# A change to a kernel

A Trainium2 kernel in raw Bass. Each change is traced through the code before it is run; then its result is given, and at the end why.

## The inputs

From the reference program:

~~~python
kernel_name = 'mk_conv_seq_d2_conv_nhwc512_r4_d6e3ec'
~~~

The reference program's inputs, by name, type and shape:

~~~text
x: float32 [8, 32, 32, 128]
L0_conv_ln_scale: float32 [128]
L0_conv_ln_bias: float32 [128]
L0_conv_w_qkv: float32 [128, 384]
L0_conv_b_qkv: float32 [384]
L0_conv_w_out: float32 [128, 128]
L0_conv_b_out: float32 [128]
L1_conv_Win: float32 [128, 128]
L1_conv_b_in: float32 [128]
L1_conv_Wq: float32 [128, 128]
L1_conv_Wk: float32 [128, 128]
L1_conv_Wv: float32 [128, 128]
L1_conv_g1: float32 [128]
L1_conv_be1: float32 [128]
L1_conv_g2: float32 [128]
L1_conv_be2: float32 [128]
L1_conv_Wf1: float32 [128, 256]
L1_conv_bf1: float32 [256]
L1_conv_Wf2: float32 [256, 128]
L1_conv_bf2: float32 [128]
L1_conv_Wout: float32 [128, 128]
L1_conv_bout: float32 [128]
~~~

## The kernel

This version passes the check below. Parts that the changes do not touch are left out, as marked.

~~~python
# ... lines 1 to 5 stand in the diff
T = SIDE * SIDE
TILES = T // P
HALF = 512
HEADS, HD = 8, 16
PAIRS = HEADS // 2
PARTS = 3
ROWS1 = PARTS * 2 * HD
MROW = PARTS * HD
STEPS = PAIRS * TILES
POOL = 4
GRID = SIDE // POOL
POS = GRID * GRID
TOPK = 16
FF = 2 * C
SCALE = HD ** -0.5
SAFE_SQUARES = 60 / SCALE * 2 / 1.02
# ... lines 22 to 61 stand in the diff
    fp32, f32r, bf16, i32 = mybir.dt.float32, mybir.dt.float32r, mybir.dt.bfloat16, mybir.dt.int32
    ALU = mybir.AluOpType
    ACT = mybir.ActivationFunctionType
    AX = mybir.AxisListType
# ... lines 66 to 69 left out
    with ExitStack() as ctx:
        def sb(name, shape, dt=fp32):
            return ctx.enter_context(nc.sbuf_tensor(name, shape, dt))
        def sem(name):
            return ctx.enter_context(nc.semaphore(name))
        wqkv_s, wo_s, win_s = sb("wqkv_s", [P, 3 * C]), sb("wo_s", [P, C]), sb("win_s", [P, C])
        wq1_s, wkv1_s, wf1_s = sb("wq1_s", [P, C]), sb("wkv1_s", [P, 2 * C]), sb("wf1_s", [P, FF])
        wk3 = sb("wk3", [P, PAIRS, PARTS, 2 * HD])
        wf2_s, wout_s = sb("wf2_s", [P, 2, C]), sb("wout_s", [P, C])
        cols = sb("cols", [P, 12])
        LNS, LNB, BQ, BK, G1, BE1, G2, BE2, BO, BF2 = (cols[:, i:i + 1] for i in (0, 1, 2, 3, 4, 5, 6, 7, 10, 11))
# ... lines 81 to 84 left out
        w2o = sb("w2o", [P, 2, C])
# ... lines 86 to 92 left out
        X, xn = sb("X", [P, TILES, C]), sb("xn", [P, TILES, C])
        xhT, xnT = sb("xhT", [P, T]), sb("xnT", [P, T])
        squares, head_mask_b = sb("squares", [P, 2, T], bf16), sb("head_mask_b", [P, 32], bf16)
        peak, prow, flag = sb("peak", [P, 1]), sb("prow", [1, 256]), sb("flag", [1, 1], i32)
        st0, ln0 = sb("st0", [P, TILES, 6]), [sb(f"ln0_{i}", [P, 8, TILES]) for i in range(2)]
        tokx_new, tokx = sb("tokx_new", [P, TILES, C]), sb("tokx", [P, TILES, C])
# ... lines 99 to 107 left out
        tok, tT, q1T = sb("tok", [P, TILES, C]), sb("tT", [P, T]), sb("q1T", [P, T])
        hT, that = sb("hT", [P, 2, T]), sb("that", [P, TILES, C])
        st1, ln1 = sb("st1", [P, TILES, 6]), sb("ln1", [P, 8, TILES])
# ... lines 111 to 123 left out
        E2T = hT[:, 1, :]
        Qt = q1h[:, 0:HALF].rearrange("p (j q) -> p j q", j=PAIRS)
        tok2T, tok2 = Y[:, :, :].rearrange("p t c -> p (t c)"), E2[:, :, :].rearrange("p (t g) k -> p t (g k)", t=TILES)
        k_ones = Y[0:1, :, :].rearrange("o t c -> o (t c)")
        S = ctx.enter_context(nc.psum_tensor("S", [P, 2, T], fp32))
        O = ctx.enter_context(nc.psum_tensor("O", [P, HALF], fp32))
        A = ctx.enter_context(nc.psum_tensor("A", [P, HALF], fp32))
        BC = [ctx.enter_context(nc.psum_tensor(f"BC{i}", [P, HALF], fp32)) for i in range(2)]
# ... lines 132 to 143 left out
        b_filled = [sem("b_filled"), sem("c_filled")]
        b_drained = [sem("b_drained"), sem("c_drained")]
        ln0_ready, xn_ready, that_ready = sem("ln0_ready"), sem("xn_ready"), sem("that_ready")
        before_done = sem("before_done")
        att_done = sem("att_done")
        after_done = sem("after_done")
# ... lines 150 to 153 left out
        stack_in = [sem(f"stack_in{j}") for j in range(PAIRS)]
# ... lines 155 to 173 left out
        def b_after(n, k):
            return b_turn_of[n, k] + 1
# ... lines 176 to 181 left out
        def wait_for_flag(eng, n):
            if n == 0:
                eng.wait_ge(first_dve, FIRST_FLAG)
            else:
                eng.wait_ge(a_drained, a_after(n, "flag", 0))
        block = ctx.enter_context(nc.Block())
        @block.sync
        def _(sp):
            def load_x(n):
                if n > 0:
                    sp.wait_ge(xn_ready, n)
                sp.dma_start(X[:, :, :], x_v[n]).then_inc(x_in, 16)
            def stack(n, j):
                if n > 0:
                    sp.wait_ge(scores_ready, 2 * STEPS * (n - 1) + 2 * TILES * (j + 1))
# ... lines 197 to 223 left out
            def stack1(n):
                for part, q in enumerate((q1h, q1h, q1l)):
                    if part == 0:
                        for h in range(2):
                            sp.wait_ge(b_drained[h], b_after(n, K_Q1 + h))
# ... lines 229 to 234 left out
            def attn_out(n, j):
                if j == 0 and n > 0:
                    for h in range(2):
                        sp.wait_ge(b_drained[h], b_after(n - 1, K_TOK + h))
                sp.wait_ge(on_ready, PAIRS * n + j + 1)
# ... lines 240 to 243 left out
            def store(n):
                for h in range(2):
                    sp.wait_ge(b_drained[h], b_after(n, K_OUT + h))
# ... lines 247 to 249 left out
            for group, loads in (
# ... lines 251 to 255 left out
                for dst, src in loads:
                    sp.dma_start(dst, src).then_inc(group, 16)
# ... lines 258 to 268 left out
            for dst, src in ((wq1_s[:, :], Wq), (wkv1_s[:, 0:C], Wk), (wkv1_s[:, C:2 * C], Wv), (wf1_s[:, :], Wf1),
# ... lines 270 to 272 left out
                sp.dma_start(dst, src).then_inc(weights_in, 16)
# ... lines 274 to 303 left out
            sp.wait_ge(out_done, 2 * 16 * IMAGES)
        @block.gpsimd
        def _(pool):
# ... lines 307 to 309 left out
            def step(n, ins):
                ins.then_inc(consts, 1)
                pool.wait_ge(consts, n)
# ... lines 313 to 327 left out
            def normalise(n):
                wait(ln0_ready, n + 1)
                if n == 1:
                    wait(first_filled, 2)
                else:
                    wait(a_filled, a_after(n - 1, "xn", 1))
                ln = ln0[n % 2]
                for t in range(TILES):
                    ins = pool.tensor_scalar(xn[:, t, :], X[:, t, :], ln[:, 0, t:t + 1], ln[:, 1, t:t + 1],
                                             ALU.subtract, ALU.mult)
                ins.then_inc(xn_ready, 1)
            def place_v(n, j):
                if n == 0:
                    wait(first_dve, 6)
                else:
                    wait(a_drained, a_after(n, "v", 1))
                    wait(pv_done, STEPS * (n - 1) + TILES * (j + 1))
# ... lines 345 to 347 left out
            def means_share(n):
                wait(fold_added, 3)
                wait(ln0_ready, n + 1)
                if n > 0:
                    wait(tokx_moved, n)
                for t in range(TILES):
                    ins = pool.tensor_scalar(tokx_new[:, t, :], win_sum[:, :], ln0[n % 2][:, 0, t:t + 1], None, ALU.mult)
                ins.then_inc(means_ready, 1)
            def square(n):
                wait(a_drained, a_after(n, "k", 1))
                for i, part in enumerate((qh, kh)):
                    ins = pool.tensor_tensor(squares[:, i, :], part[:, :].bitcast(fp32), part[:, :].bitcast(fp32), ALU.mult)
                ins.then_inc(squares_ready, 1)
            def q1_rest(n):
                for h in range(2):
                    wait(b_drained[h], b_after(n, K_Q1 + h))
# ... lines 364 to 369 left out
            def image(n):
                if n > 0:
                    place_v(n, 3)
                    wait(b_drained[1], b_after(n - 1, K_TOK + 1))
                    wait(a_drained, a_after(n, "tokx", 1))
# ... lines 375 to 386 left out
                if n + 2 < IMAGES:
                    normalise(n + 2)
                if n + 1 < IMAGES:
                    for j in range(3):
                        place_v(n + 1, j)
            for n in range(IMAGES):
                image(n)
            q1_rest(IMAGES - 1)
        @block.tensor
        def _(pe):
            def b_turn(n, k):
                if b_turn_of[n, k] > 0:
                    pe.wait_ge(b_drained[k % 2], b_turn_of[n, k])
                return BC[k % 2], b_filled[k % 2]
            def b_ready(n, k):
                pe.wait_ge(b_drained[k % 2], b_after(n, k))
            def a_turn(n, use, i):
                if a_turn_of[n, use, i] > 0:
                    pe.wait_ge(a_drained, a_turn_of[n, use, i])
            def sums_of_squares(bank, filled):
                for i in range(2):
                    for h in range(2):
                        r = 32 * (2 * i + h)
                        mm = pe.matmul(bank[r:r + 32, :], head_mask_b[:, :], squares[:, i, h * HALF:(h + 1) * HALF],
# ... lines 411 to 418 stand in the diff
                        mm = pe.transpose(A[:, t * P:(t + 1) * P], xn[:, 4 * h + t, :], ident[:, :])
                    mm.then_inc(a_filled, 1)
                if s in AT_Q + AT_K:
                    c, h = (0, AT_Q.index(s)) if s in AT_Q else (C, AT_K.index(s))
                    a_turn(n, "k" if c else "q", h)
                    pe.matmul(A[:, :], wqkv_s[:, c:c + C], half(xnT, h), start=True, stop=True).then_inc(a_filled, 1)
                if s in AT_V:
                    a_turn(n, "v", AT_V.index(s))
                    by_token(A, a_filled, [(xnT, wqkv_s[:, 2 * C:3 * C])], AT_V.index(s))
                if s in AT_TOKX:
                    a_turn(n, "tokx", AT_TOKX.index(s))
                    by_token(A, a_filled, [(xhT, win_s[:, :])], AT_TOKX.index(s))
                if s == AT_BOUND:
                    pe.wait_ge(squares_ready, n)
                    a_turn(n, "bound", 0)
                    sums_of_squares(A, a_filled)
                if s == AT_FLAG:
                    a_turn(n, "flag", 0)
                    pe.transpose(A[0:1, 0:P], peak[:, :], ident[:, :]).then_inc(a_filled, 1)
            def row_maxima(n):
                for j in range(PAIRS):
                    pe.wait_ge(stack_in[j], 32 + 16 * STACK_DMAS * (n + 1))
                if n > 0:
                    pe.wait_ge(probs_ready, 2 * STEPS * n)
                pe.sem_inc(pe_passed, 1)
                with pe.Fori(0, TILES) as t:
                    pe.wait_ge(tile_copied, TILES * n + t + 1)
                    for h in range(HEADS):
                        pe.wait_ge(max_drained, MAX_TILES * n + HEADS * t + h + 1)
                        r = 64 * (h % 2)
                        for c in range(2):
                            mm = pe.matmul(S[:, h % 2, c * HALF:(c + 1) * HALF], Qt[r:r + MROW, h // 2, :],
                                           Ks[r:r + MROW, h // 2, c * HALF:(c + 1) * HALF], start=True, stop=True)
                        mm.then_inc(max_filled, 1)
# ... lines 453 to 457 left out
            def scores(n, s, c):
# ... lines 459 to 464 left out
                for a in range(2):
                    head = slice(64 * a, 64 * a + MROW + 1)
                    mm = pe.matmul(S[:, c, a * HALF:(a + 1) * HALF], Ks[head, j, kb * P:(kb + 1) * P],
                                   Qs[head, j, c * HALF:(c + 1) * HALF], start=True, stop=True)
                mm.then_inc(scores_ready, 1)
            def weighted(n, s):
                j, kb = s // TILES, s % TILES
                pe.wait_ge(probs_ready, 2 * STEPS * n + 2 * s + 2)
                if kb == 0:
                    pe.wait_ge(va_ready, PAIRS * n + j + 1)
                    if n > 0 or j > 0:
                        pe.wait_ge(o_turned, PAIRS * n + j)
                for a in range(2):
                    for c in range(2):
                        r = 32 * (2 * a + c)
                        mm = pe.matmul(O[r:r + 32, :], Va[:, kb, 2 * j + a, :], Pr[:, (STEPS * n + s) % 3, c, a * HALF:(a + 1) * HALF],
                                       start=(kb == 0), stop=(kb == TILES - 1))
                mm.then_inc(pv_done, 1)
            def turn4(bank, filled, src, h):
                for t in range(4):
                    mm = pe.transpose(bank[:, t * P:(t + 1) * P], src[:, 4 * h + t, :], ident[:, :])
                mm.then_inc(filled, 1)
            def by_token(bank, filled, pairs, h):
                for t in range(4):
                    c = (4 * h + t) * P
                    for i, (lhs, w) in enumerate(pairs):
                        mm = pe.matmul(bank[:, t * P:(t + 1) * P], lhs[:, c:c + P], w, start=(i == 0),
# ... lines 492 to 512 stand in the diff
                        mm = pe.matmul(bank[0:ROWS1, j * POS:(j + 1) * POS], wk3[:, j, :, :].rearrange("p a b -> p (a b)"),
                                       pooled[:, :], start=True, stop=True)
                    mm.then_inc(filled, 1)
# ... lines 516 to 522 stand in the diff
                        pe.wait_ge(q1_stacked, 16 * STACK1_DMAS * (n + 1))
                    for h in range(2):
# ... lines 525 to 588 stand in the diff
            pe.wait_ge(consts, 2)
            for _ in range(WAKE):
                pe.matmul(FIRST[4][:, 0:P], ident[:, :], ident[:, :], start=True, stop=True)
            for h in range(2):
                pe.wait_ge(xn_ready if h else half_xn, 1)
                turn4(FIRST[6 + h], first_filled, xn, h)
# ... lines 595 to 601 left out
            pe.transpose(BC[0][:, 0:P], wo_s[:, :], ident[:, :])
            pe.transpose(BC[0][:, P:2 * P], wf2_s[:, 0, :], ident[:, :])
            pe.transpose(BC[0][:, 2 * P:3 * P], wf2_s[:, 1, :], ident[:, :]).then_inc(folded, 1)
# ... lines 605 to 607 left out
            pe.matmul(BC[1][:, 0:C], wT[:, 0, :], win_s[:, :], start=True, stop=True)
            pe.matmul(BC[1][:, C:2 * C], wT[:, 1, :], wout_s[:, :], start=True, stop=True)
            pe.matmul(BC[1][:, 2 * C:3 * C], wT[:, 2, :], wout_s[:, :], start=True, stop=True).then_inc(folded, 1)
            pe.matmul(BC[0][:, 0:C], vecB[:, 0, :], win_s[:, :], start=True, stop=True)
            pe.matmul(BC[0][:, C:2 * C], vecB[:, 1, :], wout_s[:, :], start=True, stop=True)
            pe.wait_ge(vsetup, 1)
            pe.matmul(BC[0][:, 2 * C:3 * C], all_ones[:, :], win_s[:, :], start=True, stop=True).then_inc(folded, 1)
# ... lines 615 to 623 left out
            def image(n):
                wait_for_flag(pe, n)
                pe.sem_inc(pe_passed, 1)
                with pe.If(pe.value_load(flag[0:1, 0:1], min_val=0, max_val=HEADS) > 0):
# ... lines 628 to 631 left out
                for s in range(STEPS):
# ... lines 633 to 637 left out
                    if n > 0:
                        before_tasks(n, STEPS + s)
                    if n + 1 < IMAGES:
                        before_tasks(n + 1, s)
                    if n > 1:
                        after_tasks(n - 2, STEPS + s)
                    if n > 0:
                        after_tasks(n - 1, s)
                weighted(n, STEPS - 2)
                weighted(n, STEPS - 1)
            image(0)
            pe.wait_ge(weights_in, 16 * WEIGHT_DMAS)
            pe.wait_ge(first_dve, FIRST_DVE)
            for n in range(1, IMAGES):
                image(n)
            for s in range(AFTER_END):
                for _ in range(WARM.get(s, 0)):
                    for a in range(2):
                        head = slice(64 * a, 64 * a + MROW + 1)
                        pe.matmul(S[:, 0, a * HALF:(a + 1) * HALF], Ks[head, 0, 0:P], Qs[head, 0, 0:HALF], start=True, stop=True)
                after_tasks(IMAGES - 2, STEPS + s)
                after_tasks(IMAGES - 1, s)
        @block.scalar
        def _(act):
            def drain_b(n, k):
                act.wait_ge(b_filled[k % 2], b_after(n, k))
                return BC[k % 2], b_drained[k % 2]
            def exps(n, s, c):
                g = STEPS * n + s
                act.wait_ge(scores_ready, 2 * g + c + 1)
                if c == 0 and g > 2:
# ... lines 669 to 705 stand in the diff
                        act.activation(hT[:, f, :], hT[:, f, :], ACT.Gelu).then_inc(gelu_ready, 1)
            act.wait_ge(fold_in, 16 * FOLD_DMAS)
# ... lines 708 to 720 left out
            act.activation(wT[:, :, :].rearrange("p a c -> p (a c)"), BC[0][:, 0:3 * P], ACT.Copy).then_inc(fold_copied, 1)
            for i, part in enumerate((qh, kh)):
                if i == 1:
                    act.wait_ge(folded, 2)
                    act.activation(wow[:, :], BC[1][:, 0:C], ACT.Copy)
                    act.activation(w2o[:, :, :].rearrange("p a c -> p (a c)"), BC[1][:, C:3 * C], ACT.Copy).then_inc(fold_copied, 1)
# ... lines 727 to 729 left out
            def image(n):
                for s in range(STEPS):
                    exps(n, s, 0)
                    exps(n, s, 1)
                    if n + 1 < IMAGES:
                        before_tasks(n + 1, s)
                    if n > 1:
                        after_tasks(n - 2, STEPS + s)
                    if n > 0:
                        after_tasks(n - 1, s)
            image(0)
            act.wait_ge(weights_in, 16 * WEIGHT_DMAS)
            for n in range(1, IMAGES):
                image(n)
            for s in range(AFTER_END):
                after_tasks(IMAGES - 2, STEPS + s)
                after_tasks(IMAGES - 1, s)
        @block.vector
        def _(dve):
            def step(own, ins):
                ins.then_inc(own[0], 1)
                own[2] += 1
                dve.wait_ge(own[0], own[1] + own[2])
            def drain_a(n, use, i):
                dve.wait_ge(a_filled, a_after(n, use, i))
# ... lines 755 to 764 stand in the diff
                dve.tensor_tensor(v, v_e, v_o, ALU.add)
                step(own, dve.tensor_tensor(d, m_e, m_o, ALU.subtract))
                dve.tensor_scalar(mean, mean, 0.5, None, ALU.mult)
                dve.tensor_scalar(v, v, 1.0 / C, eps, ALU.mult, ALU.add)
                step(own, dve.scalar_tensor_tensor(out=w, in0=d, scalar=0.25, in1=d, op0=ALU.mult, op1=ALU.mult))
                step(own, dve.tensor_tensor(v, v, w, ALU.add))
                dve.tensor_scalar(w, v, -0.5, None, ALU.mult)
                step(own, dve.tensor_scalar(y.bitcast(i32), v.bitcast(i32), -0.5, RSQRT_MAGIC, ALU.mult, ALU.add))
                for k in range(3):
                    step(own, dve.tensor_tensor(g, y, y, ALU.mult))
                    step(own, dve.tensor_tensor(d, g, w, ALU.mult))
                    ins = dve.scalar_tensor_tensor(out=y, in0=d, scalar=1.5, in1=y, op0=ALU.add, op1=ALU.mult)
                    if k < 2:
                        step(own, ins)
                if deviation:
                    step(own, ins)
                    ins = dve.tensor_tensor(ln[:, 6, :], v, y, ALU.mult)
                ins.then_inc(ready, 1)
            def drain_tokx(bank, ln, h):
                for i in range(4):
                    t = 4 * h + i
                    ins = dve.scalar_tensor_tensor(out=tokx_new[:, t, :], in0=bank[:, i * C:(i + 1) * C],
                                                   scalar=ln[:, 6, t:t + 1], in1=tokx_new[:, t, :], op0=ALU.mult, op1=ALU.add)
                return ins
# ... lines 789 to 796 left out
            def bound(own, row):
# ... lines 798 to 803 left out
                return dve.tensor_scalar(flag[:, :], prow[:, 224:225], SAFE_SQUARES, None, ALU.is_gt)
            def before_tasks(n, s):
                if s in AT_Q + AT_K:
                    h = AT_Q.index(s) if s in AT_Q else AT_K.index(s)
                    if s == AT_Q[0]:
                        for j in range(PAIRS):
                            dve.wait_ge(stack_in[j], 32 + 16 * STACK_DMAS * n)
                    drain_a(n, "k" if s in AT_K else "q", h)
                    drain_qk(own_before, A[:, :], s in AT_K, h).then_inc(a_drained, 1)
                if s in AT_V:
                    dve.wait_ge(va_ready, PAIRS * n)
                    drain_a(n, "v", AT_V.index(s))
                    drain_v(A, AT_V.index(s)).then_inc(a_drained, 1)
                if s in AT_TOKX:
                    h = AT_TOKX.index(s)
                    dve.wait_ge(means_ready, n + 1)
                    drain_a(n, "tokx", h)
                    drain_tokx(A, ln0[n % 2], h).then_inc(a_drained, 1)
                if s == AT_BOUND:
                    drain_a(n, "bound", 0)
                    dve.tensor_reduce(peak[:, :], A[:, :], AX.X, ALU.max).then_inc(a_drained, 1)
                if s == AT_FLAG:
                    dve.wait_ge(mrow_in, 16 * HEADS * n)
                    drain_a(n, "flag", 0)
# ... lines 828 to 834 stand in the diff
                dve.sem_inc(dve_passed, 1)
                with dve.Fori(0, TILES) as t:
                    dve.wait_ge(max_filled, MAX_TILES * n + HEADS * t + 1)
                    for a in range(2):
                        head = slice(64 * a, 64 * a + MROW)
                        ins = dve.tensor_copy(Qt[head, :, :], Qs[head, :, bass.ds(t * P, P)].bitcast(fp32))
                    ins.then_inc(tile_copied, 1)
                    for h in range(HEADS):
                        dve.wait_ge(max_filled, MAX_TILES * n + HEADS * t + h + 2)
                        dve.tensor_reduce(mx[:, bass.ds(h * TILES + t, 1)], S[:, h % 2, :], AX.X, ALU.max)\
# ... lines 845 to 847 left out
            def divide_o(n, j):
                own = own_attention
                if n > 0 or j > 0:
                    dve.wait_ge(on_ready, PAIRS * n + j)
                dve.wait_ge(pv_done, STEPS * n + TILES * (j + 1))
                dve.transpose(OT[:, :, :].rearrange("p q e -> p (q e)"), O[:, :]).then_inc(o_turned, 1)
                dve.wait_ge(o_turned, PAIRS * n + j + 1)
                step(own, dve.reciprocal(rden[:, :].unsqueeze(2), OT[:, :, HD:HD + 1]))
                step(own, dve.tensor_tensor(OT[:, :, 0:HD], OT[:, :, 0:HD], rden[:, :].unsqueeze(2).to_broadcast([P, 16, HD]),
                                            ALU.mult))
                if n > 0 or j >= 2:
# ... lines 859 to 866 stand in the diff
                                            ALU.subtract, ALU.mult)
# ... lines 868 to 882 stand in the diff
                        step(own, dve.tensor_reduce(fields.rearrange("p (y x) -> p y x", x=GRID),
# ... lines 884 to 890 stand in the diff
                        for a in range(2):
                            ins = dve.tensor_scalar(K1s[rows1, :, a, :], part[rows1, :, :].bitcast(fp32),
                                                    pair_mask[rows1, a:a + 1], None, ALU.mult)
                        return ins
# ... lines 895 to 897 left out
                    step(own, place(slice(0, ROWS1), k1h))
                    place(low, k1l).then_inc(drained, 1)
# ... lines 900 to 906 stand in the diff
                        bank, drained = drain_b(n, k)
                        ins = dve.tensor_reduce(r8[:, 2 * j + h:2 * j + h + 1], bank[:, :], AX.X, ALU.max)
                        if k < K_RT - 1:
                            ins.then_inc(drained, 1)
# ... lines 911 to 921 stand in the diff
                    step(own, dve.tensor_tensor(rsel[:, :], rB[:, :], ident[0:POS, 0:POS], ALU.mult))
                    step(own, dve.tensor_reduce(rcol[:, :], rsel[:, :], AX.X, ALU.add))
                    dve.tensor_scalar(rgt[:, :], rB[:, :], rcol[:, 0:1], None, ALU.is_gt)
                    step(own, dve.scalar_tensor_tensor(out=rsel[:, :], in0=rB[:, :], scalar=rcol[:, 0:1], in1=below[:, :],
                                                      op0=ALU.is_equal, op1=ALU.mult))
                    step(own, dve.tensor_tensor(rgt[:, :], rgt[:, :], rsel[:, :], ALU.add))
# ... lines 928 to 934 stand in the diff
                                      mask.to_broadcast([P, HEADS, TOPK]), ALU.mult).then_inc(drained, 1)
                    bank, drained = drain_b(n, K_SELV)
# ... lines 937 to 943 stand in the diff
                        step(own, dve.tensor_reduce(m2[:, G * h:G * h + G], sc, AX.X, ALU.max))
# ... lines 945 to 951 stand in the diff
                        step(own, dve.tensor_reduce(den2[:, g], E2[:, g, :], AX.X, ALU.add))
# ... lines 953 to 972 stand in the diff
            dve.memset(all_ones[:, :], 1.0)
            dve.memset(ones_row[:, :], 1.0)
# ... lines 975 to 981 left out
            dve.tensor_copy(iota_f[:, :], iota_i[:, :]).then_inc(vsetup, 1)
# ... lines 983 to 989 stand in the diff
                if t == 3:
                    ins.then_inc(half_xn, 1)
            ins.then_inc(xn_ready, 1)
# ... lines 993 to 1004 left out
            dve.tensor_tensor(tok_bias[:, :], BC[0][:, 0:C], rows[:, 1, :], ALU.add).then_inc(fold_added, 1)
            dve.tensor_tensor(out_bias[:, :], BC[0][:, C:2 * C], rows[:, 2, :], ALU.add).then_inc(fold_added, 1)
            dve.tensor_copy(win_sum[:, :], BC[0][:, 2 * C:3 * C]).then_inc(fold_added, 1)
            dve.wait_ge(first_filled, 9)
            dve.tensor_reduce(peak[:, :], FIRST[4], AX.X, ALU.max).then_inc(first_dve, 1)
            dve.wait_ge(first_filled, 10)
            bound(own, FIRST[5][0:1, 0:P]).then_inc(first_dve, 1)
            assert own[2] == FIRST_STEPS
            dve.wait_ge(means_ready, 1)
            for h in range(2):
                dve.wait_ge(first_filled, 11 + h)
                drain_tokx(BC[h], ln0[0], h).then_inc(first_dve, 1)
            def image(n):
                wait_for_flag(dve, n)
                dve.sem_inc(dve_passed, 1)
                with dve.If(dve.value_load(flag[0:1, 0:1], min_val=0, max_val=HEADS) > 0):
# ... lines 1021 to 1025 left out
                for s in range(STEPS):
                    if s > 0 and s % TILES == 0:
                        divide_o(n, s // TILES - 1)
                    if n > 0:
                        before_tasks(n, STEPS + s)
                    if n + 1 < IMAGES:
                        before_tasks(n + 1, s)
                    if n > 1:
                        after_tasks(n - 2, STEPS + s)
                    if n > 0:
                        after_tasks(n - 1, s)
                    if n == 0 and s == 0:
                        first_norm(1)
                    if s == AT_LN0 and n + 2 < IMAGES:
                        first_norm(n + 2)
                divide_o(n, PAIRS - 1)
            image(0)
            dve.wait_ge(weights_in, 16 * WEIGHT_DMAS)
            for n in range(1, IMAGES):
                image(n)
            for s in range(AFTER_END):
                after_tasks(IMAGES - 2, STEPS + s)
                after_tasks(IMAGES - 1, s)
_INS = ['x', 'L0_conv_ln_scale', 'L0_conv_ln_bias', 'L0_conv_w_qkv', 'L0_conv_b_qkv', 'L0_conv_w_out', 'L0_conv_b_out',
        'L1_conv_Win', 'L1_conv_b_in', 'L1_conv_Wq', 'L1_conv_Wk', 'L1_conv_Wv', 'L1_conv_g1', 'L1_conv_be1',
        'L1_conv_g2', 'L1_conv_be2', 'L1_conv_Wf1', 'L1_conv_bf1', 'L1_conv_Wf2', 'L1_conv_bf2', 'L1_conv_Wout',
        'L1_conv_bout']
_OUTS = [((8, 32, 32, 128), 'float32')]
def kernel(**inputs):
    import numpy as _np
    import concourse.bacc as _bacc
    from concourse import mybir as _mybir
    from concourse.bass_utils import run_bass_kernel_spmd as _run
# ... lines 1059 to 1064 left out
    for i, (shape, dtype) in enumerate(_OUTS):
# ... lines 1066 to 1071 left out
~~~

## The check

Each version is built for the chip and then run in the instruction-level simulator with its race detector on. The run must end, and the outputs must be finite and agree with the reference within bounds. A version can fail by a data race, a semaphore race, a deadlock, NaN or inf, wrong values, a read of memory that it has not written, or a refusal by the build. The simulator fills memory that was never written with NaN and refuses most reads of bytes that still belong to an earlier tile.

## Change 1, to the kernel above

~~~diff
--- before.py
+++ after.py
@@ -1,5 +1,6 @@
 import concourse.bass as bass
 from concourse import mybir
+from collections import namedtuple
 from contextlib import ExitStack
 P = 128
 IMAGES, SIDE, C = 8, 32, 128
@@ -22,40 +23,48 @@
 LN0_EPS, LN1_EPS = 1e-6, 1e-3
 RSQRT_MAGIC = float(0x5F3759DF)
 AT_LN0 = 22
-AT_XN, AT_Q, AT_K, AT_V, AT_TOKX = (10, 12), (15, 17), (19, 21), (23, 31), (32, 33)
+AT_XN, AT_XN_SECOND = (2, 5), (6, 8)
+AT_Q, AT_K, AT_V, AT_TOKX = (15, 17), (19, 21), (23, 25), (29, 33)
 AT_BOUND, AT_FLAG = 26, 28
-AT_TOK, AT_T, AT_Q1, AT_PK, AT_SC, AT_RT, AT_RB = 3, 8, 9, 12, (15, 16, 17, 18), 19, 20
-AT_SEL, AT_S2, AT_E2, AT_PT, AT_TOK2, AT_TT2, AT_T2 = 22, 25, 25, 27, 29, 30, 34
-AT_FF, AT_GELU, AT_OUT = (37, 39), 41, (43, 45)
-AFTER_END = 46
-WARM = {AT_TOK: 4, AT_T: 28, AT_PK: 8, AT_SC[0]: 36, AT_SEL: 8, AT_PT: 16, AT_T2: 22, AT_OUT[0]: 8}
+After = namedtuple("After", "tok norm1 t q1 pk sc rt rb sel s2 exp2 e2 pt tok2 norm2 tt2 t2 ff gelu wout out")
+USUAL = After(tok=3, norm1=8, t=12, q1=13, pk=15, sc=(18, 19, 20, 21), rt=22, rb=23, sel=25, s2=27, exp2=28, e2=28, pt=30,
+              tok2=31, norm2=34, tt2=33, t2=37, ff=(39, 39), gelu=39, wout=40, out=(41, 43))
+ENDING = After(tok=3, norm1=5, t=9, q1=10, pk=12, sc=(15, 16, 17, 18), rt=19, rb=20, sel=21, s2=22, exp2=23, e2=24, pt=25,
+               tok2=26, norm2=27, tt2=27, t2=30, ff=(31, 31), gelu=31, wout=32, out=(33, 34))
+AFTER_END = 44
+def plan(n):
+    return ENDING if n >= IMAGES - 2 else USUAL
+def xn_steps(n):
+    return AT_XN_SECOND if n == 1 else AT_XN
+WARM = {ENDING.tok: 4, ENDING.t: 28, ENDING.pk: 8, ENDING.sc[0]: 36, ENDING.sel: 8, ENDING.pt: 16, ENDING.t2: 22, ENDING.out[0]: 8}
 WAKE = 24
 K_TOK, K_T, K_Q1, K_PK, K_PV, K_SC, K_RT, K_RB, K_SELK, K_SELV = 0, 2, 4, 6, 7, 8, 16, 17, 18, 19
 K_S2, K_PT, K_TOK2, K_TT2, K_T2, K_FF, K_OUT = 20, 22, 24, 26, 28, 30, 34
 FIRST_STEPS = 18
-A_USES = {**{AT_XN[h]: ("xn", h) for h in range(2)}, **{AT_Q[h]: ("q", h) for h in range(2)},
-          **{AT_K[h]: ("k", h) for h in range(2)}, **{AT_V[h]: ("v", h) for h in range(2)},
-          **{AT_TOKX[h]: ("tokx", h) for h in range(2)}, AT_BOUND: ("bound", 0), AT_FLAG: ("flag", 0)}
-B_USES = {AT_TOK: (K_TOK, 2), AT_T: (K_T, 2), AT_Q1: (K_Q1, 2), AT_PK: (K_PK, 2),
-          **{AT_SC[j]: (K_SC + 2 * j, 2) for j in range(PAIRS)}, AT_RT: (K_RT, 1), AT_RB: (K_RB, 1),
-          AT_SEL: (K_SELK, 2), AT_S2: (K_S2, 2), AT_PT: (K_PT, 2), AT_TOK2: (K_TOK2, 2), AT_TT2: (K_TT2, 2),
-          AT_T2: (K_T2, 2), **{AT_FF[f]: (K_FF + 2 * f, 2) for f in range(2)}, **{AT_OUT[h]: (K_OUT + h, 1) for h in range(2)}}
 def a_turns():
     turns = {}
     for g in range(STEPS * (IMAGES + 1)):
         for n in range(1, IMAGES):
-            use = A_USES.get(g - STEPS * (n - 1))
-            if use is not None:
-                turns[n, use[0], use[1]] = len(turns)
+            for use, steps in (("xn", xn_steps(n)), ("q", AT_Q), ("k", AT_K), ("v", AT_V), ("tokx", AT_TOKX),
+                               ("bound", (AT_BOUND,)), ("flag", (AT_FLAG,))):
+                for i, s in enumerate(steps):
+                    if s == g - STEPS * (n - 1):
+                        turns[n, use, i] = len(turns)
     return turns
+def b_uses(at):
+    return ((at.tok, K_TOK, 2), (at.t, K_T, 2), (at.q1, K_Q1, 2), (at.pk, K_PK, 2),
+            *((at.sc[j], K_SC + 2 * j, 2) for j in range(PAIRS)), (at.rt, K_RT, 1), (at.rb, K_RB, 1), (at.sel, K_SELK, 2),
+            (at.s2, K_S2, 2), (at.pt, K_PT, 2), (at.tok2, K_TOK2, 2), (at.tt2, K_TT2, 2), (at.t2, K_T2, 2),
+            *((at.ff[f], K_FF + 2 * f, 2) for f in range(2)), (at.wout, K_OUT, 2))
 def b_turns():
     turns, used = {}, [0, 0]
     for g in range(STEPS * (IMAGES + 3)):
         for n in range(IMAGES):
-            k0, count = B_USES.get(g - STEPS * (n + 1), (0, 0))
-            for k in range(k0, k0 + count):
-                turns[n, k] = used[k % 2]
-                used[k % 2] += 1
+            for s, k0, count in b_uses(plan(n)):
+                if s == g - STEPS * (n + 1):
+                    for k in range(k0, k0 + count):
+                        turns[n, k] = used[k % 2]
+                        used[k % 2] += 1
     return turns
 def two_layers(nc, x, ln_scale, ln_bias, w_qkv, b_qkv, w_out, b_out, Win, b_in, Wq, Wk, Wv, g1, be1, g2, be2,
                Wf1, bf1, Wf2, bf2, Wout, bout, out):
@@ -411,8 +420,8 @@
                                        start=True, stop=True)
                 mm.then_inc(filled, 1)
             def before_tasks(n, s):
-                if s in AT_XN:
-                    h = AT_XN.index(s)
+                if s in xn_steps(n):
+                    h = xn_steps(n).index(s)
                     pe.wait_ge(xn_ready, n + 1)
                     a_turn(n, "xn", h)
                     for t in range(4):
@@ -492,21 +501,22 @@
                                        stop=(i == len(pairs) - 1))
                 mm.then_inc(filled, 1)
             def after_tasks(n, s):
-                if s == AT_TOK:
+                at = plan(n)
+                if s == at.tok:
                     for side in range(2):
                         pe.wait_ge(attn_in[side], 16 * ATTN_DMAS * (PAIRS // 2) * (n + 1))
                     for h in range(2):
                         by_token(*b_turn(n, K_TOK + h), [(attnT, wow[:, :])], h)
-                if s == AT_T:
+                if s == at.t:
                     for h in range(2):
                         pe.wait_ge(that_ready, 4 * n + 1 + h)
                         turn4(*b_turn(n, K_T + h), that, h)
-                if s == AT_Q1:
+                if s == at.q1:
                     for h in range(2):
                         b_ready(n, K_T + h)
                         bank, filled = b_turn(n, K_Q1 + h)
                         pe.matmul(bank[:, :], wq1_s[:, :], half(tT, h), start=True, stop=True).then_inc(filled, 1)
-                if s == AT_PK:
+                if s == at.pk:
                     pe.wait_ge(pooled_ready, 2 * n + 2)
                     bank, filled = b_turn(n, K_PK)
                     for j in range(PAIRS):
@@ -516,7 +526,7 @@
                     bank, filled = b_turn(n, K_PV)
                     pe.matmul(bank[0:POS, 0:2 * C], pooled[:, :], wkv1_s[:, :], start=True, stop=True).then_inc(filled, 1)
                 for j in range(PAIRS):
-                    if s != AT_SC[j]:
+                    if s != at.sc[j]:
                         continue
                     if j == 0:
                         b_ready(n, K_PK)
@@ -525,64 +535,67 @@
                         bank, filled = b_turn(n, K_SC + 2 * j + h)
                         pe.matmul(bank[:, :], K1s[:, j, :, :].rearrange("p a b -> p (a b)"), half(Q1s[0:ROWS1, j, :], h),
                                   start=True, stop=True).then_inc(filled, 1)
-                if s == AT_RT:
+                if s == at.rt:
                     b_ready(n, K_RT - 1)
                     bank, filled = b_turn(n, K_RT)
                     pe.sem_inc(pe_passed, 1)
                     pe.transpose(bank[0:1, 0:P], r1[:, :], ident[:, :]).then_inc(filled, 1)
-                if s == AT_RB:
+                if s == at.rb:
                     b_ready(n, K_RT)
                     bank, filled = b_turn(n, K_RB)
                     pe.matmul(bank[0:POS, 0:POS], ones_row[:, :], red[:, :], start=True, stop=True).then_inc(filled, 1)
-                if s == AT_SEL:
+                if s == at.sel:
                     pe.wait_ge(hot_ready, n + 1)
                     bank, filled = b_turn(n, K_SELK)
                     pe.matmul(bank[:, 0:TOPK], pkv[:, 0:C], hot[:, 0, :], start=True, stop=True).then_inc(filled, 1)
                     bank, filled = b_turn(n, K_SELV)
                     pe.matmul(bank[:, 0:C], hot[:, :, :].rearrange("p a b -> p (a b)"), pkv[:, C:2 * C],
                               start=True, stop=True).then_inc(filled, 1)
-                if s == AT_S2:
+                if s == at.s2:
                     b_ready(n, K_Q1)
                     b_ready(n, K_Q1 + 1)
                     b_ready(n, K_SELK)
                     for h in range(2):
                         by_token(*b_turn(n, K_S2 + h), [(q1T, bd_k[:, :, :].rearrange("p a b -> p (a b)"))], h)
-                if s == AT_PT:
+                if s == at.pt:
                     for h in range(2):
                         pe.wait_ge(e2_ready, 2 * n + 1 + h)
                         turn4(*b_turn(n, K_PT + h), E2[:, :, :].rearrange("p (t h) k -> p t (h k)", t=TILES), h)
-                if s == AT_TOK2:
+                if s == at.tok2:
                     for h in range(2):
                         b_ready(n, K_PT + h)
                         by_token(*b_turn(n, K_TOK2 + h), [(E2T, bd_v[:, :, :].rearrange("p a b -> p (a b)"))], h)
-                if s == AT_TT2:
+                if s == at.tt2:
                     for h in range(2):
                         b_ready(n, K_TOK2 + h)
                         turn4(*b_turn(n, K_TT2 + h), tok2, h)
-                if s == AT_T2:
+                if s == at.t2:
                     for h in range(2):
                         pe.wait_ge(that_ready, 4 * n + 3 + h)
                         turn4(*b_turn(n, K_T2 + h), that, h)
-                if s in AT_FF:
-                    f = AT_FF.index(s)
+                for f in range(2):
+                    if s != at.ff[f]:
+                        continue
                     for h in range(2):
                         b_ready(n, K_T2 + h)
                         bank, filled = b_turn(n, K_FF + 2 * f + h)
                         pe.matmul(bank[:, :], wf1_s[:, f * C:(f + 1) * C], half(tT, h), start=True, stop=True)\
                             .then_inc(filled, 1)
-                if s in AT_OUT:
-                    h = AT_OUT.index(s)
-                    bank, filled = b_turn(n, K_OUT + h)
-                    for t in range(4):
-                        c = (4 * h + t) * P
-                        pe.matmul(bank[:, t * P:(t + 1) * P], tok2T[:, c:c + P], wout_s[:, :], start=(t == 0), stop=False)
+                if s == at.wout:
+                    for h in range(2):
+                        bank, filled = b_turn(n, K_OUT + h)
+                        for t in range(4):
+                            c = (4 * h + t) * P
+                            pe.matmul(bank[:, t * P:(t + 1) * P], tok2T[:, c:c + P], wout_s[:, :], start=(t == 0), stop=False)
+                if s in at.out:
+                    h = at.out.index(s)
                     for f in range(2):
                         pe.wait_ge(gelu_ready, 2 * n + 1 + f)
                         for t in range(4):
                             c = (4 * h + t) * P
-                            mm = pe.matmul(bank[:, t * P:(t + 1) * P], hT[:, f, c:c + P], w2o[:, f, :],
+                            mm = pe.matmul(BC[h][:, t * P:(t + 1) * P], hT[:, f, c:c + P], w2o[:, f, :],
                                            start=False, stop=(t == 3 and f == 1))
-                    mm.then_inc(filled, 1)
+                    mm.then_inc(b_filled[h], 1)
             def by_token_first(bank, lhs, w, h):
                 by_token(bank, first_filled, [(lhs, w)], h)
             pe.sem_inc(max_filled, 1)
@@ -669,37 +682,38 @@
                     act.wait_ge(pv_done, g - 2)
                 act.activation(Pr[:, g % 3, c, :], S[:, c, :], ACT.Exp, scale=SCALE).then_inc(probs_ready, 1)
             def before_tasks(n, s):
-                if s in AT_XN:
-                    h = AT_XN.index(s)
+                if s in xn_steps(n):
+                    h = xn_steps(n).index(s)
                     act.wait_ge(a_filled, a_after(n, "xn", h))
                     act.activation(half(xhT, h), A[:, :], ACT.Copy)
                     act.activation(half(xnT, h), A[:, :], ACT.Identity, bias=LNB, scale=LNS).then_inc(a_drained, 1)
             def after_tasks(n, s):
-                if s in (AT_T, AT_T2):
-                    g, be, k0 = (G1, BE1, K_T) if s == AT_T else (G2, BE2, K_T2)
+                at = plan(n)
+                if s in (at.t, at.t2):
+                    g, be, k0 = (G1, BE1, K_T) if s == at.t else (G2, BE2, K_T2)
                     for h in range(2):
                         bank, drained = drain_b(n, k0 + h)
                         act.activation(half(tT, h), bank[:, :], ACT.Identity, bias=be, scale=g).then_inc(drained, 1)
-                if s == AT_Q1:
+                if s == at.q1:
                     if n > 0:
                         act.wait_ge(q1_stacked, 16 * STACK1_DMAS * n)
                     for h in range(2):
                         bank, drained = drain_b(n, K_Q1 + h)
                         act.activation(half(q1T, h), bank[:, :], ACT.Copy)
                         act.activation(half(q1h, h), bank[:, :], ACT.Copy).then_inc(drained, 1)
-                if s in (AT_PT, AT_TT2):
-                    dst, k0 = {AT_PT: (E2T, K_PT), AT_TT2: (tok2T, K_TT2)}[s]
-                    if s == AT_TT2 and n > 0:
+                if s in (at.pt, at.tt2):
+                    dst, k0 = {at.pt: (E2T, K_PT), at.tt2: (tok2T, K_TT2)}[s]
+                    if s == at.tt2 and n > 0:
                         act.wait_ge(out_done, 2 * 16 * n)
                     for h in range(2):
                         bank, drained = drain_b(n, k0 + h)
                         act.activation(half(dst, h), bank[:, :], ACT.Copy).then_inc(drained, 1)
-                if s == AT_S2:
+                if s == at.exp2:
                     for h in range(2):
                         act.wait_ge(b_drained[h], b_after(n, K_S2 + h))
                         g = slice(TILES * HEADS // 2 * h, TILES * HEADS // 2 * (h + 1))
                         act.activation(E2[:, g, :], E2[:, g, :], ACT.Exp, scale=SCALE).then_inc(e2_exp, 1)
-                if s == AT_GELU:
+                if s == at.gelu:
                     for f in range(2):
                         for h in range(2):
                             act.wait_ge(b_drained[h], b_after(n, K_FF + 2 * f + h))
@@ -755,10 +769,11 @@
             def drain_b(n, k):
                 dve.wait_ge(b_filled[k % 2], b_after(n, k))
                 return BC[k % 2], b_drained[k % 2]
-            def layer_norm(own, src, st, ln, eps, ready, deviation=False):
+            def statistics(src, st):
                 for t in range(TILES):
                     ins = dve.bn_stats(st[:, t, :], src[:, t, :])
-                step(own, ins)
+                return ins
+            def layer_norm(own, st, ln, eps, ready, deviation=False):
                 m_e, v_e, m_o, v_o = (st[:, :, i] for i in (1, 2, 4, 5))
                 mean, y, d, v, w, g = (ln[:, i, :] for i in range(6))
                 dve.tensor_tensor(mean, m_e, m_o, ALU.add)
@@ -828,7 +843,8 @@
                     bound(own_before, A[0:1, 0:P]).then_inc(a_drained, 1)
             def first_norm(n):
                 dve.wait_ge(x_in, 16 * (n + 1))
-                layer_norm(own_before, X, st0, ln0[n % 2], LN0_EPS, ln0_ready, deviation=True)
+                step(own_before, statistics(X, st0))
+                layer_norm(own_before, st0, ln0[n % 2], LN0_EPS, ln0_ready, deviation=True)
             def row_maxima(n):
                 for j in range(PAIRS):
                     dve.wait_ge(stack_in[j], 32 + 16 * STACK_DMAS * (n + 1))
@@ -859,8 +875,6 @@
                     dve.wait_ge(attn_in[j % 2], 16 * ATTN_DMAS * (PAIRS // 2 * n + j // 2))
                 dve.transpose(On[:, j % 2, :], OT[:, :, :].rearrange("p q e -> p (q e)")).then_inc(on_ready, 1)
             def normal_form(own, src):
-                layer_norm(own, src, st1, ln1, LN1_EPS, after_done)
-                own[2] += 1
                 dve.wait_ge(own[0], own[1] + own[2])
                 for t in range(TILES):
                     ins = dve.tensor_scalar(that[:, t, :], src[:, t, :], ln1[:, 0, t:t + 1], ln1[:, 1, t:t + 1],
@@ -868,15 +882,20 @@
                     if t % 4 == 3:
                         ins.then_inc(that_ready, 1)
             def after_tasks(n, s):
+                at = plan(n)
                 own = own_after
-                if s == AT_TOK:
+                if s == at.tok:
                     dve.wait_ge(tokx_moved, n + 1)
                     for h in range(2):
                         bank, drained = drain_b(n, K_TOK + h)
                         dve.tensor_tensor(flat4(tok, h), bank[:, :], flat4(tokx, h), ALU.add).then_inc(drained, 1)
                         dve.wait_ge(drained, b_after(n, K_TOK + h))
+                    step(own, statistics(tok, st1))
+                    own[2] += 1
+                    layer_norm(own, st1, ln1, LN1_EPS, after_done)
+                if s == at.norm1:
                     normal_form(own, tok)
-                if s == AT_T:
+                if s == at.t:
                     for h in range(2):
                         dve.wait_ge(b_drained[h], b_after(n, K_T + h))
                         fields = pooled[:, POS // 2 * h:POS // 2 * (h + 1)]
@@ -884,7 +903,7 @@
                                                     half(tT, h).rearrange("p (y a x b) -> p y x a b", y=GRID // 2, a=POOL, x=GRID),
                                                     AX.XY, ALU.add))
                         dve.tensor_scalar(fields, fields, 1.0 / POOL ** 2, None, ALU.mult).then_inc(pooled_ready, 1)
-                if s == AT_PK:
+                if s == at.pk:
                     bank, drained = drain_b(n, K_PK)
                     keys = bank[0:ROWS1, 0:PAIRS * POS].rearrange("p (j k) -> p j k", j=PAIRS)
                     def place(rows1, part):
@@ -900,7 +919,7 @@
                     bank, drained = drain_b(n, K_PV)
                     dve.tensor_copy(pkv[:, :], bank[0:POS, 0:2 * C]).then_inc(drained, 1)
                 for j in range(PAIRS):
-                    if s != AT_SC[j]:
+                    if s != at.sc[j]:
                         continue
                     for h in range(2):
                         k = K_SC + 2 * j + h
@@ -911,11 +930,11 @@
                     if j == PAIRS - 1:
                         step(own, ins)
                         dve.tensor_reduce(r1[:, :], r8[:, :], AX.X, ALU.max).then_inc(b_drained[1], 1)
-                if s == AT_RT:
+                if s == at.rt:
                     bank, drained = drain_b(n, K_RT)
                     step(own, dve.tensor_copy(rrow[:, :], bank[0:1, 0:P]))
                     dve.tensor_tensor(red[:, :], rrow[:, 0:POS], rrow[:, POS:2 * POS], ALU.max).then_inc(drained, 1)
-                if s == AT_RB:
+                if s == at.rb:
                     bank, drained = drain_b(n, K_RB)
                     dve.tensor_copy(rB[:, :], bank[0:POS, 0:POS]).then_inc(drained, 1)
                     dve.wait_ge(drained, b_after(n, K_RB))
@@ -928,7 +947,7 @@
                     step(own, dve.tensor_reduce(rank[:, :], rgt[:, :], AX.X, ALU.add))
                     dve.tensor_scalar(hot[:, :, :], iota_f[:, :].unsqueeze(1).to_broadcast([POS, HEADS, TOPK]),
                                       rank[:, 0:1], None, ALU.is_equal).then_inc(hot_ready, 1)
-                if s == AT_SEL:
+                if s == at.sel:
                     mask = head_mask[:, :].unsqueeze(2)
                     bank, drained = drain_b(n, K_SELK)
                     dve.tensor_tensor(bd_k[:, :, :], bank[:, 0:TOPK].unsqueeze(1).to_broadcast([P, HEADS, TOPK]),
@@ -937,7 +956,7 @@
                     dve.tensor_tensor(bd_v[:, :, :], bank[:, 0:C].rearrange("p (h d) -> p h d", h=HEADS),
                                       mask.to_broadcast([P, HEADS, HD]), ALU.mult).then_inc(drained, 1)
                 G = TILES * HEADS // 2
-                if s == AT_S2:
+                if s == at.s2:
                     for h in range(2):
                         bank, drained = drain_b(n, K_S2 + h)
                         sc = bank[:, :].rearrange("p (g k) -> p g k", k=TOPK)
@@ -945,7 +964,7 @@
                         dve.tensor_tensor(E2[:, G * h:G * h + G, :], sc,
                                           m2[:, G * h:G * h + G].unsqueeze(2).to_broadcast([P, G, TOPK]),
                                           ALU.subtract).then_inc(drained, 1)
-                if s == AT_E2:
+                if s == at.e2:
                     for h in range(2):
                         g = slice(G * h, G * h + G)
                         dve.wait_ge(e2_exp, 2 * n + 1 + h)
@@ -953,20 +972,26 @@
                         step(own, dve.reciprocal(m2[:, g], den2[:, g]))
                         dve.tensor_tensor(E2[:, g, :], E2[:, g, :], m2[:, g].unsqueeze(2).to_broadcast([P, G, TOPK]),
                                           ALU.mult).then_inc(e2_ready, 1)
-                if s == AT_TOK2:
+                if s == at.tok2:
                     for h in range(2):
                         bank, drained = drain_b(n, K_TOK2 + h)
                         dve.tensor_tensor(flat4(tok2, h), bank[:, :], flat4(tok, h), ALU.add).then_inc(drained, 1)
                         dve.wait_ge(drained, b_after(n, K_TOK2 + h))
+                    step(own, statistics(tok2, st1))
+                if s == at.norm2 - 2:
+                    own[2] += 1
+                    layer_norm(own, st1, ln1, LN1_EPS, after_done)
+                if s == at.norm2:
                     normal_form(own, tok2)
-                if s in AT_FF:
-                    f = AT_FF.index(s)
+                for f in range(2):
+                    if s != at.ff[f]:
+                        continue
                     for h in range(2):
                         bank, drained = drain_b(n, K_FF + 2 * f + h)
                         dve.tensor_scalar(hT[:, f, h * HALF:(h + 1) * HALF], bank[:, :], cols[:, 8 + f:9 + f], None, ALU.add)\
                             .then_inc(drained, 1)
-                if s in AT_OUT:
-                    h = AT_OUT.index(s)
+                if s in at.out:
+                    h = at.out.index(s)
                     bank, drained = drain_b(n, K_OUT + h)
                     dve.tensor_tensor(tiles4(Y, h), bank[:, :].rearrange("p (t c) -> p t c", t=4),
                                       out_bias[:, :].unsqueeze(1).to_broadcast([P, 4, C]), ALU.add).then_inc(drained, 1)
@@ -983,7 +1008,8 @@
             own_before, own_after, own_attention = [before_done, 0, 0], [after_done, 0, 0], [att_done, 0, 0]
             own = [first_steps, 0, 0]
             dve.wait_ge(x_in, 16)
-            layer_norm(own, X, st0, ln0[0], LN0_EPS, ln0_ready, deviation=True)
+            step(own, statistics(X, st0))
+            layer_norm(own, st0, ln0[0], LN0_EPS, ln0_ready, deviation=True)
             dve.wait_ge(ln0_ready, 1)
             for t in range(TILES):
                 ins = dve.tensor_scalar(xn[:, t, :], X[:, t, :], ln0[0][:, 0, t:t + 1], ln0[0][:, 1, t:t + 1], ALU.subtract, ALU.mult)
~~~

### Trace

1. The hunks in order.
- Constants: `AT_XN` becomes (2, 5), or (6, 8) for image 1; `AT_V` becomes (23, 25); `AT_TOKX` becomes (29, 33). `USUAL` and `ENDING` plans replace the single set of after-steps, `AFTER_END` is 44, and `a_turns`, `b_uses` and `b_turns` follow.
- PE `before_tasks`: `xn_steps(n)` decides when xn is transposed into A.
- PE `after_tasks`: plan lookups throughout. The `wout` products into BC[0] and BC[1] are split from the `out` products, which now name `BC[h]` and `b_filled[h]`.
- ACT: plan lookups, with the exp moved to `at.exp2`.
- DVE `layer_norm`: split into `statistics(src, st)`, which fills st0 or st1, and the arithmetic on `ln`.
- DVE `first_norm` and the setup: `step(..., statistics(...))`, then `layer_norm`.
- DVE `normal_form`: loses its `layer_norm` call and its `own[2] += 1`.
- DVE `after_tasks`: the statistics and `layer_norm` run at `at.tok`, or at `at.tok2` and `at.norm2 - 2`; `normal_form` runs at `at.norm1` and `at.norm2`. These touch st1, ln1, that and after_done.

2. A-bank turns. Image 1's xn uses g = 6 and 8, q 15 and 17, k 19 and 21, v 23 and 25, bound 26, flag 28, tokx 29 and 33. Image 2's xn uses g = 34 and 37. At g = 33 only tokx(1, 1) falls, so turns 0 to 11 are image 1 and turn 12 is xn(2, 0). PE and DVE call `before_tasks(n, STEPS + s)` before `before_tasks(n + 1, s)`, which matches n ascending in `a_turns`.

3. Could the earlier xn overwrite xhT while tokx still reads it? Image 2's first xhT write follows `act.wait_ge(a_filled, a_after(n, "xn", h))`. That increment belongs to turn 12, issued after tokx(1, 1) at turn 11. The Trainium skill on TensorE states that MATMULs start and complete in program order, so the reads at turn 11 are over. Closed.

4. Can image 1's xn be ready at step 6 of image 0? DVE runs `first_norm(1)` at the end of step 0, and the pool's `normalise(1)` waits on `ln0_ready` 2 and `first_filled` 2. Neither needs step 6. Parts of the pool's image 0 are left out, but the printed waits form no cycle.

5. The split output accumulation. USUAL opens both BC banks at step 40 and closes them at 41 and 43. The next image is then at its steps 8 to 11, and its B uses are at 3 and 12, so no other turn enters. The first product has `start=(t == 0)` and the later ones have start false, so each column block overwrites cleared bits once and then adds. `BC[h]` is the same bank as `b_turn(n, K_OUT + h)`, since K_OUT = 34 is even. Nothing wrong here.

6. Is `that` reused too early? Image n's t2 reads it at step 37, and image n+1's norm1 writes it at step 40 on the same clock. Before that, DVE passes `drain_b(n, K_FF + 2 * f + h)` at step 39, a PE product issued after the t2 transposes. The PE order covers the reads.

7. Setup statistics. The old `layer_norm` did `step(own, ins)` on its last `bn_stats`; now `step(own, statistics(X, st0))` does it outside. The arithmetic adds 1 (d), 1 (w), 1 (v), 1 (y), then 2 per k for three k, plus one for each k < 2, plus one for `deviation`. That is 4 + 6 + 2 + 1 = 13, and 14 with the statistics step, the same as before the split. `assert own[2] == FIRST_STEPS` therefore sees an unchanged count. The closing increment goes to `ln0_ready`, which is not `own`, so no adjustment is needed in this path.

8. The after layer differs, because `ready` is `after_done`, the same semaphore as `own_after[0]`. The old order was `layer_norm(own, src, st1, ln1, LN1_EPS, after_done)`, then `own[2] += 1`, then the wait. The manual addition stood for the final `ins.then_inc(ready, 1)`. The new order in `at.tok` is:
 `step(own, statistics(tok, st1))`
 `own[2] += 1`
 `layer_norm(own, st1, ln1, LN1_EPS, after_done)`
Question: do the waits inside `layer_norm` now ask for an increment that has not been issued?

9. Run by hand for the first use: n = 0, s = 3 inside DVE `image(1)`. `own_after` starts as `[after_done, 0, 0]`, and no earlier after task uses it.
- Statistics step: one increment takes after_done to 1; own[2] = 1; the wait for 1 passes.
- `own[2] += 1` makes own[2] = 2, with after_done still 1.
- `layer_norm` issues mean and v, neither with an increment.
- `step(own, dve.tensor_tensor(d, m_e, m_o, ALU.subtract))`: the increment takes after_done to 2; own[2] = 3; `dve.wait_ge(own[0], own[1] + own[2])` asks for 0 + 3.
The value is 2.

10. Who could supply the third increment? The one that the manual addition represents is `ins.then_inc(ready, 1)` on the last instruction of the same `layer_norm`. It sits behind this wait on the same DVE queue. Every printed increment of after_done comes from DVE through `step` or this `ready`. A foreign one in the left-out lines is not visible, and the old exact accounting left no need for it. `own[1]` is 0 from construction, and no printed line alters it.

11. Does the DVE reach step 9's point? Its `at.tok` task waits on `tokx_moved` 1 and on the b_filled of K_TOK; image 0's attention output feeds the latter through `attn_in`. The hand-over is unchanged in kind. Image 0's own steps contain no after tasks, so the fault is not met sooner.

12. Remaining places. The `at.norm2 - 2` site has the same inversion: `own[2] += 1` precedes `layer_norm`. For USUAL it falls at step 32, after tok2 at 31; for ENDING at 25, where tok2 is 26, so ln1 would be computed from the old st1, a wrong-value fault. Both lie behind the first hang. `row_maxima` and the flag path do not touch after_done.

13. Weighing. The stopped wait is certain on every schedule: DVE needs after_done at 3 and only 2 increments precede it. DVE then stops, its drains of BC and A cease, and PE, ACT and the DMA queues stall behind it. The ENDING order of norm2 against tok2 would give wrong values but is met much later. No earlier race or illegal operand follows from the printed lines. The forecast is a deadlock at image 0's first after-task normalisation.

Verdict before the run: it deadlocks (chance of passing: 3 in 100).

### Result

The version deadlocked.

~~~text
DeadlockException: Deadlock detected!
simulate(): machine quiescent with 52 timeline(s) still parked — deadlock:
  core 0 I-1307: parked on SemWait { wait: SyncWait { sync_type: semaphore, id: 119, ant_name: Some("b_drained"), wait_mode: sem_ge_imm, wait_value: Some(3), wait_reg: None }, receive_overhead_ns: 8 }
  core 0 I-2479: parked on SemWait { wait: SyncWait { sync_type: semaphore, id: 145, ant_name: Some("o_turned"), wait_mode: sem_ge_imm, wait_value: Some(5), wait_reg: None }, receive_overhead_ns: 29 }
  core 0 I-300: parked on SemWait { wait: SyncWait { sync_type: semaphore, id: 146, ant_name: Some("on_ready"), wait_mode: sem_ge_imm, wait_value: Some(5), wait_reg: None }, receive_overhead_ns: 0 }
[cut]
~~~

## Trying a fix

Step 9 holds: `after_done` never reaches 3, so `divide_o(1, 0)` never supplies `on_ready` 5 or `o_turned` 5. Count after `layer_norm`, twice. Step 12's early ENDING norm needs `norm2 - 1`. ENDING's `t` at 9 also meets USUAL's bank open until 43: delay ENDING, for the last image only.

~~~diff
--- before.py
+++ after.py
@@ -30,9 +30,9 @@
 USUAL = After(tok=3, norm1=8, t=12, q1=13, pk=15, sc=(18, 19, 20, 21), rt=22, rb=23, sel=25, s2=27, exp2=28, e2=28, pt=30,
               tok2=31, norm2=34, tt2=33, t2=37, ff=(39, 39), gelu=39, wout=40, out=(41, 43))
-ENDING = After(tok=3, norm1=5, t=9, q1=10, pk=12, sc=(15, 16, 17, 18), rt=19, rb=20, sel=21, s2=22, exp2=23, e2=24, pt=25,
-               tok2=26, norm2=27, tt2=27, t2=30, ff=(31, 31), gelu=31, wout=32, out=(33, 34))
+ENDING = After(tok=3, norm1=8, t=12, q1=13, pk=15, sc=(18, 19, 20, 21), rt=22, rb=23, sel=24, s2=25, exp2=26, e2=27, pt=28,
+               tok2=29, norm2=30, tt2=30, t2=33, ff=(34, 34), gelu=34, wout=35, out=(36, 37))
 AFTER_END = 44
 def plan(n):
-    return ENDING if n >= IMAGES - 2 else USUAL
+    return ENDING if n == IMAGES - 1 else USUAL
 def xn_steps(n):
     return AT_XN_SECOND if n == 1 else AT_XN
@@ -892,6 +892,6 @@
                         dve.wait_ge(drained, b_after(n, K_TOK + h))
                     step(own, statistics(tok, st1))
+                    layer_norm(own, st1, ln1, LN1_EPS, after_done)
                     own[2] += 1
-                    layer_norm(own, st1, ln1, LN1_EPS, after_done)
                 if s == at.norm1:
                     normal_form(own, tok)
@@ -979,7 +979,7 @@
                         dve.wait_ge(drained, b_after(n, K_TOK2 + h))
                     step(own, statistics(tok2, st1))
-                if s == at.norm2 - 2:
+                if s == at.norm2 - 1:
+                    layer_norm(own, st1, ln1, LN1_EPS, after_done)
                     own[2] += 1
-                    layer_norm(own, st1, ln1, LN1_EPS, after_done)
                 if s == at.norm2:
                     normal_form(own, tok2)
~~~

Each internal wait now asks only for increments already issued. `norm2 - 1` falls at 33, or at 29 in `tok2`'s own step. Image 7 reaches `norm1` at clock 40, after the `ff` drains that cover `that`, and `t` at 44, after `out` at 43. The earlier A turns and the left-out order of the SP and pool queues remain the risk; the printed waits fit both, so a pass is the likelier result. Chance of passing: 77 in 100.

The patched version passed the check.

The run confirms that the patched version ends with right values; it was not run on a chip. The patch cures the fault, but no run tested its hunks alone, so the need for the new plan is argued, not proven. It gives up part of the change: image 6 now follows `USUAL`, image 7's `ENDING` starts `norm1` and all later tasks three steps later, except its second `layer_norm`, which moves from step 25 to 29, and `USUAL`'s second `layer_norm` moves from step 32 to 33.

## Why change 1 failed

A running count used as a wait target may include only increments that do not themselves stand behind that wait. The rule comes from the code: `step` waits for `own[1] + own[2]`, and `layer_norm` gives its last increment after all its inner waits. Before the change, `normal_form` added 1 only after that call, which protected these lines. A chip would hang too, since the wait is unsatisfiable (not run).

The trace in hindsight. The forecast was right, by the real cause; steps 8 to 10 decided it.

Step 5 is false for image 6, which uses `ENDING`: "its B uses are at 3 and 12". Its first three are at 3, 9 and 10. Image 5 opens both banks at 40 and fills bank 1 last at 43, so PE at 41 would wait in `b_turn` for a drain of its own later fill: a second deadlock.

Step 6 is false there too: "image n+1's norm1 writes it at step 40". Image 6's falls at 37, beside image 5's `t2`, with no wait for those reads.

Neither was run. The patched version removes both: image 6 follows `USUAL`, and image 7's `ENDING` has `norm1=8` and `t=12`. Step 12's stale `st1` is gone too, with `at.norm2 - 1`, which in `ENDING` is the step of `tok2`, after its statistics. Step 4 leaned on left-out Pool lines.

To carry over. When a helper that waits on a running count is split or moved, replay the count against issued increments at each call, especially where its final signal uses the same semaphore. Where two schedules coexist, also check the image pair at the changeover.
